# A change to a kernel

A Trainium2 kernel in raw Bass. Each change is traced through the code before it is run; then its result is given, and at the end why.

## The inputs

From the reference program:

~~~python
kernel_name = 'mk_sandwich_d2_jaxref_r8_4a3301'
~~~

The reference program's inputs, by name, type and shape:

~~~text
L0_attn_x: float32 [2, 1024, 128]
L0_attn_Wq: float32 [512, 128]
L0_attn_Wk: float32 [512, 128]
L0_attn_Wv: float32 [1024, 128]
L0_ffn_gate_w: float32 [8, 128]
L0_ffn_w1: float32 [8, 128, 128]
L0_ffn_b1: float32 [8, 128]
L0_ffn_w2: float32 [8, 128, 128]
L0_ffn_b2: float32 [8, 128]
L0_ffn_w3: float32 [8, 128, 128]
L0_ffn_b3: float32 [8, 128]
L0_ffn_sw1: float32 [256, 128]
L0_ffn_sw2: float32 [256, 128]
L0_ffn_sw3: float32 [128, 256]
L1_attn_Wq: float32 [128, 128]
L1_attn_bq: float32 [128]
L1_attn_Wk: float32 [128, 128]
L1_attn_bk: float32 [128]
L1_attn_Wv: float32 [128, 128]
L1_attn_bv: float32 [128]
L1_attn_Wo: float32 [128, 128]
L1_attn_bo: float32 [128]
L1_ffn_wqkv: float32 [2, 128, 1536]
L1_ffn_q_scale: float32 [2, 64]
L1_ffn_k_scale: float32 [2, 64]
L1_ffn_wo: float32 [2, 512, 128]
L1_ffn_ln_g: float32 [2, 128]
L1_ffn_ln_b: float32 [2, 128]
L1_ffn_w1: float32 [2, 128, 682]
L1_ffn_b1: float32 [2, 682]
L1_ffn_w2: float32 [2, 341, 128]
L1_ffn_b2: float32 [2, 128]
~~~

## The kernel

This version passes the check below. Parts that the changes do not touch are left out, as marked.

~~~python
from contextlib import ExitStack
import concourse.bass as bass
from concourse import mybir
F32 = mybir.dt.float32
BF16 = mybir.dt.bfloat16
U32 = mybir.dt.uint32
U16 = mybir.dt.uint16
ALU = mybir.AluOpType
ACT = mybir.ActivationFunctionType
AX_X = mybir.AxisListType.X
P = 128
D = 128
BATCH, SEQ = 2, 1024
TOK = BATCH * SEQ
TILES = TOK // P
# ... lines 16 to 27 left out
DEPTH, H2, HD2, WIN = 2, 8, 64, 64
# ... lines 29 to 91 left out
SPREADS += [("ffn", l, b, g) for l in range(DEPTH) for b in range(BATCH) for g in range(HALF)]
# ... lines 93 to 113 left out
def build(nc, a, out):
    with ExitStack() as ctx:
# ... lines 116 to 119 left out
        x_sb = sb("x_sb", [P, TILES, D])
        xn = sb("xn", [P, TILES, D])
# ... lines 122 to 124 left out
        stats = sb("stats", [P, TILES, 6])
        mv = sb("mv", [P, TILES, 2])
        sd = sb("sd", [P, TILES])
        rstd = sb("rstd", [P, TILES])
        eps_c = sb("eps_c", [P, 1])
        tpre = sb("tpre", [P, 2])
        ps = ctx.enter_context(nc.psum_tensor("ps", [P, 8, CH], F32))
# ... lines 132 to 161 left out
        work2 = sb("work2", [P, DEPTH * 3 * INNER])
# ... lines 163 to 167 left out
        iota8 = sb("iota8", [P, TILES, E0])
# ... lines 169 to 175 left out
        gmax = sb("gmax", [P, TILES])
        gsum = sb("gsum", [P, TILES])
        top_i = sb("top_i", [P, TILES, E0], U32)
# ... lines 179 to 184 left out
        v_nat = sb("v_nat", [P, TILES, P])
# ... lines 186 to 209 left out
        w4qkv = work2[:, :].rearrange("p (l n) -> p l n", l=DEPTH)
        w4o = w0v[:, 0:4, :].rearrange("p s c -> p (s c)").rearrange("p (l n c) -> p l n c", l=DEPTH, c=P)
        b4 = sb("b4", [P, DEPTH, 9])
# ... lines 213 to 215 left out
        rot_c, at = carve(0, TILES, 2, HD2)
        rot_s, at = carve(at, TILES, 2, HD2)
# ... lines 218 to 220 left out
        hT, at = carve(at, WIN + TOK)
        gbuf, at = carve(at, 2, 3, CH)
        w4up, at = carve(at, DEPTH, 2 * HID)
        w4down, at = carve(at, DEPTH, 3, P)
        qk_scale, at = carve(at, DEPTH, 2, HD2)
# ... lines 226 to 242 left out
        d_va = pf[:, 5632:6656].rearrange("p (n c) -> p n c", n=2)
        d_vs = pf[:, 6656:7680].rearrange("p (n c) -> p n c", n=2)
# ... lines 245 to 333 left out
        s_c_pv = sem("s_c_pv")
        s_c_o = sem("s_c_o")
        s_c_back = sem("s_c_back")
        s_c_on = sem("s_c_on")
        s_c_onT = sem("s_c_onT")
        s_c_oT = sem("s_c_oT")
        s_c_bp = sem("s_c_bp")
        s_c_by = sem("s_c_by")
        s_c_y = sem("s_c_y")
        s_c_yc = sem("s_c_yc")
        s_ld_d = sem("s_ld_d")
        s_ld_r = sem("s_ld_r")
        s_d_qkp = sem("s_d_qkp")
        s_d_vp = sem("s_d_vp")
        s_d_m = sem("s_d_m")
        s_d_sq = sem("s_d_sq")
        s_d_ss = sem("s_d_ss")
        s_d_cl = sem("s_d_cl")
        s_d_rn = sem("s_d_rn")
        s_d_add = sem("s_d_add")
        s_d_kq = sem("s_d_kq")
        s_d_qkt = sem("s_d_qkt")
        s_d_qT = sem("s_d_qT")
        s_d_kT = sem("s_d_kT")
        s_d_v = sem("s_d_v")
        s_d_addk = sem("s_d_addk")
        s_d_vs = sem("s_d_vs")
        s_d_s = sem("s_d_s")
        s_d_nm = sem("s_d_nm")
        s_d_nm8 = sem("s_d_nm8")
        s_d_e = sem("s_d_e")
        s_d_rr = sem("s_d_rr")
        s_d_p = sem("s_d_p")
        s_d_pt = sem("s_d_pt")
        s_d_pT = sem("s_d_pT")
        s_d_pTa = sem("s_d_pTa")
        s_d_o = sem("s_d_o")
        s_d_oT = sem("s_d_oT")
        s_d_w = sem("s_d_w")
        s_d_z = sem("s_d_z")
        s_f_hT = sem("s_f_hT")
        s_d_hT = sem("s_d_hT")
        s_f_hp = sem("s_f_hp")
        s_f_xn = sem("s_f_xn")
        s_f_xp = sem("s_f_xp")
        s_f_yT = sem("s_f_yT")
        s_f_g = sem("s_f_g")
        s_f_a = sem("s_f_a")
        s_f_ge = sem("s_f_ge")
        s_f_u = sem("s_f_u")
        s_f_y = sem("s_f_y")
        s_f_z = sem("s_f_z")
# ... lines 386 to 391 stand in the diff
                sp.dma_start(x_sb[:, b * QT:(b + 1) * QT, :],
                             a["L0_attn_x"][b].rearrange("(t p) d -> p t d", p=P)).then_inc(s_ld_x[b], 16)
            load_x(0)
            sp.dma_start(ident[:, :], a["c_ident"]).then_inc(s_ld_w0, 16)
            sp.dma_start(wnat[:, 0:4, :], a["L0_attn_Wq"].rearrange("(n p) d -> p n d", p=P)).then_inc(s_ld_w0, 16)
            sp.dma_start(wnat[:, 4:8, :], a["L0_attn_Wk"].rearrange("(n p) d -> p n d", p=P)).then_inc(s_ld_w0, 16)
            sp.dma_start(wnat[:, 8:16, :], a["L0_attn_Wv"].rearrange("(n p) d -> p n d", p=P)).then_inc(s_ld_wv, 16)
            load_x(1)
            for i, w in enumerate(("L0_ffn_w1", "L0_ffn_w2", "L0_ffn_w3")):
                sp.dma_start(fnat[:, 8 * i:8 * i + 8, :], a[w].rearrange("e h d -> h e d")).then_inc(s_ld_f, 16)
            sp.dma_start(fnat[:, 24:26, :], a["L0_ffn_sw1"].rearrange("(n p) d -> p n d", p=P)).then_inc(s_ld_f, 16)
            sp.dma_start(fnat[:, 26:28, :], a["L0_ffn_sw2"].rearrange("(n p) d -> p n d", p=P)).then_inc(s_ld_f, 16)
            sp.dma_start(fnat[:, 28:30, :], a["L0_ffn_sw3"].rearrange("d (n i) -> d n i", n=2)).then_inc(s_ld_f, 16)
            for i, w in enumerate(("L0_ffn_gate_w", "L0_ffn_b1", "L0_ffn_b2", "L0_ffn_b3")):
                sp.dma_start(gnat[8 * i:8 * i + 8, :], a[w]).then_inc(s_ld_f, 16)
            sp.dma_start(sel_f[:, :, :, :], a["c_sel"]).then_inc(s_ld_f, 16)
            sp.dma_start(iota8[:, :, :], a["c_iota8"]).then_inc(s_ld_f, 16)
            for i, w in enumerate(("L1_attn_Wq", "L1_attn_Wk", "L1_attn_Wv", "L1_attn_Wo")):
                sp.dma_start(nat3[:, i, :], a[w]).then_inc(s_ld_c, 16)
            for i, w in enumerate(("L1_attn_bq", "L1_attn_bk")):
                for g in range(GROUPS):
                    r = 4 * HD1 * g
                    sp.dma_start(b3n[r:r + 4 * HD1, i:i + 1], a[w][r:r + 4 * HD1].rearrange("(j e) -> e j", j=4),
                                 allow_slow_non_contiguous=True).then_inc(s_ld_c, 16)
            sp.dma_start(b3n[:, 2:3], a["L1_attn_bv"].rearrange("(d o) -> d o", o=1)).then_inc(s_ld_c, 16)
            sp.dma_start(rel[:, :], a["c_rel"]).then_inc(s_ld_c, 16)
            sp.dma_start(c_mask[:, :].bitcast(U16), a["c_cmask"]).then_inc(s_ld_c, 16)
            sp.dma_start(b3o[:, :], a["L1_attn_bo"].rearrange("(d o) -> d o", o=1)).then_inc(s_ld_c, 16)
            def c_store(b):
                for w in range(2):
                    sp.wait_ge(s_c_r2, 2 * b + w + 1)
                    sp.dma_start(scr[w, :, b, :, :].rearrange("n p c -> p n c"), c_part[b][:, w, :, :])\
                      .then_inc(s_c_scr, 16)
            def c_stack(s):
                g, b, buf = s % GROUPS, s // GROUPS, s % 3
                heads = slice(4 * HD1 * g, 4 * HD1 * (g + 1))
                sp.dma_start(c_q2[buf][0:FAR, :, :].bitcast(U16), a["c_far"][0, g, 0:FAR]).then_inc(s_c_stack[buf], 16)
                sp.dma_start(c_k2[buf][0:FAR, :, :].bitcast(U16), a["c_far"][1, g, 0:FAR]).then_inc(s_c_stack[buf], 16)
                sp.dma_start(c_k2[buf][SHALLOW:DEEP, :, :].bitcast(U16), a["c_far"][1, g, FAR:FAR + 3])\
                  .then_inc(s_c_stack[buf], 16)
                for part, times in enumerate((3, 3, 2)):
                    r = FAR + 24 * part
                    q = scr[0, part, b, heads, :].rearrange("(e j) n -> e (j n)", j=4)
                    k = scr[1, 0:times, b, heads, :].rearrange("t (e j) n -> t e (j n)", j=4)
                    sp.dma_start(c_q2[buf][r:r + HD1 * times, :, :].rearrange("p j n -> p (j n)"),
                                 q.unsqueeze(0).to_broadcast([times, HD1, 4 * SEQ])).then_inc(s_c_stack[buf], 16)
                    sp.dma_start(c_k2[buf][r:r + HD1 * times, :, :].rearrange("p j n -> p (j n)"), k)\
                      .then_inc(s_c_stack[buf], 16)
            c_store(0)
            sp.wait_ge(s_c_scr, 32)
            c_stack(0)
            c_stack(1)
            for s in range(SEQS):
                sp.wait_ge(s_c_split, 4 * (s + 1))
                sp.dma_start(m_scr[s % 2].rearrange("n p c -> p n c"), c_np[:, :, :]).then_inc(s_c_mout, 16)
                sp.wait_ge(s_c_mout, 16 * (s + 1))
                sp.dma_start(c_q2[s % 3][SHALLOW:DEEP, :, :],
                             m_scr[s % 2].rearrange("n (j t) c -> n j (t c)", j=4)).then_inc(s_c_mrow, 16)
                if s == 0:
                    sp.wait_ge(s_e_x2, UNITS_B)
                    c_stack(2)
                    c_store(1)
                    sp.wait_ge(s_c_scr, 64)
                if 1 <= s and s + 2 < SEQS:
                    sp.wait_ge(s_c_turned, NPARTS * s)
                    c_stack(s + 2)
                if s == 1:
                    sp.wait_ge(s_ld_z, 1)
                    sp.dma_start(w4qkv[:, :, :], a["L1_ffn_wqkv"].rearrange("l d n -> d l n")).then_inc(s_ld_d, 16)
                    sp.dma_start(w4o, a["L1_ffn_wo"].rearrange("l (n p) d -> p l n d", p=P)).then_inc(s_ld_d, 16)
            sp.wait_ge(s_y2, 1)
            sp.dma_start(base_c, a["c_rotc"].rearrange("(t p) n d -> p t n d", p=P)).then_inc(s_ld_r, 16)
            sp.dma_start(base_s, a["c_rots"].rearrange("(t p) n d -> p t n d", p=P)).then_inc(s_ld_r, 16)
            sp.dma_start(mask_f, a["c_mask"]).then_inc(s_ld_r, 16)
            sp.dma_start(w4up[:, :, :], a["L1_ffn_w1"].rearrange("l d n -> d l n")).then_inc(s_ld_d, 16)
            for l in range(DEPTH):
                for m, (r, n) in enumerate(M1):
                    sp.dma_start(w4down[0:n, l, m, :], a["L1_ffn_w2"][l, r:r + n, :]).then_inc(s_ld_d, 16)
                    for part in range(2):
                        sp.dma_start(b4[0:n, l, 3 * part + m:3 * part + m + 1],
                                     a["L1_ffn_b1"][l, HID * part + r:HID * part + r + n]
                                     .rearrange("(d o) -> d o", o=1)).then_inc(s_ld_d, 16)
                for m, w in enumerate(("L1_ffn_b2", "L1_ffn_ln_g", "L1_ffn_ln_b")):
# ... lines 475 to 480 stand in the diff
                    sp.dma_start(out[b, g * CH:(g + 1) * CH].rearrange("(t p) d -> p t d", p=P),
# ... lines 482 to 489 stand in the diff
        def _(pe):
            def norm_in(k):
                for g in range(NCH):
                    pe.wait_ge(s_xn, NCH * k + g + 1)
                    for i in range(4):
                        ins = pe.transpose(ps[:, g, i * P:(i + 1) * P], xn[:, 4 * g + i, :], ident[:, :])
                    ins.then_inc(s_xTp, 1)
            def norm_out(k, src=yT):
                for g in range(NCH):
                    for i in range(4):
                        t = 4 * g + i
                        ins = pe.transpose(ps[:, g, i * P:(i + 1) * P], src[:, t * P:(t + 1) * P], ident[:, :])
                    ins.then_inc(s_yp, 1)
            def half_in(k, b, g, bank):
                pe.wait_ge(s_xn, group_no(k, b, g))
                for i in range(4):
                    ins = pe.transpose(ps[:, bank, i * P:(i + 1) * P], xn[:, QT * b + 4 * g + i, :], ident[:, :])
                ins.then_inc(s_xTp, 1)
            def half_out(k, b, g, bank, src=yT):
                for i in range(4):
                    t = QT * b + 4 * g + i
                    ins = pe.transpose(ps[:, bank, i * P:(i + 1) * P], src[:, t * P:(t + 1) * P], ident[:, :])
                ins.then_inc(s_yp, 1)
            def turn_w0(g):
                for i in range(4):
                    ins = pe.transpose(ps[:, 4 + g, i * P:(i + 1) * P], wnat[:, 4 * g + i, :], ident[:, :])
                ins.then_inc(s_w0p, 1)
            def turn_f(g):
                if g == 0:
                    pe.wait_ge(s_ld_f, 16 * 12)
                    pe.wait_ge(s_a_v1, 1)
                elif g == 7:
                    pe.wait_ge(s_ft, g)
                    pe.wait_ge(s_a_oadd, 4)
                else:
                    pe.wait_ge(s_ft, g)
                if g == 8:
                    ins = pe.transpose(ps[:, 7, 0:STRIP], gnat[:, :], ident[0:STRIP, 0:STRIP])
                else:
                    for i in range(min(4, 30 - 4 * g)):
                        ins = pe.transpose(ps[:, 7, i * P:(i + 1) * P], fnat[:, 4 * g + i, :], ident[:, :])
                ins.then_inc(s_fp, 1)
            def a_proj_q(m):
                b, p = m // PAIRS, m % PAIRS
                for n in range(2):
                    ins = pe.matmul(ps[:, n, :], w0q[:, p, :], xT[:, b * SEQ + n * CH:b * SEQ + (n + 1) * CH],
                                    start=True, stop=True)
                ins.then_inc(s_a_projq, 1)
            def a_proj_k(m):
                b, p = m // PAIRS, m % PAIRS
                for n in range(2):
                    ins = pe.matmul(ps[:, 2 + n, :], w0k[:, p, :], xT[:, b * SEQ + n * CH:b * SEQ + (n + 1) * CH],
# ... lines 542 to 950 left out
                    c_project(1, ((1, 1),))
                if u == 20:
                    c_project_v(1)
                if u == UNITS + 2:
                    pe.wait_ge(s_c_fl, 8)
                    pe.wait_ge(s_c_v, 4)
                if u % UNITS == 1 and 1 <= u // UNITS <= SEQS:
                    c_turn_max(u // UNITS - 1)
                for c in range(DONE[u], DONE[u + 1]):
                    c_turned(c)
                    kt = ended(c - 2)
                    if kt is not None:
                        c_weigh((c - 2) // NPARTS, kt)
                    if c >= NPARTS and c % NPARTS == 5:
                        c_turn_out(c // NPARTS - 1)
                    if c == NPARTS * (SEQS - 1) + 20:
                        c_join(0)
                        c_join(1)
            c_weigh(SEQS - 1, QT - 2)
            c_weigh(SEQS - 1, QT - 1)
            c_turn_out(SEQS - 1)
            c_join(2)
            c_join(3)
            pe.wait_ge(s_c_yc, NCH)
            norm_out(2)
            norm_in(3)
            pe.wait_ge(s_d_init, 1)
            def proj_qk(l, t):
                    n, par = TILES * l + t, t % 2
                    pe.wait_ge(s_d_hT, NCH * l + t // 4 + 1)
                    if exists(t, -1):
                        pe.wait_ge(s_d_m, n)
                        pe.wait_ge(s_d_sq, n)
                    for i in range(2):
                        ins = pe.matmul(ps[:, i, :], hT[:, WIN + t * P:WIN + (t + 1) * P], w4qkv[:, l, i * INNER:(i + 1) * INNER],
                                        start=True, stop=True)
                    ins.then_inc(s_d_qkp, 1)
            def step(l, t, piece=None):
                    n, par = TILES * l + t, t % 2
                    if exists(t, 0):
                        pe.wait_ge(s_d_kq, n + 1)
                        if exists(t, -2):
                            pe.wait_ge(s_d_pTa, n - 1)
                            pe.wait_ge(s_d_pT, n - 1)
                        for i in range(2 * 4):
                            ins = pe.transpose(ps[:, 4 + i // 4, (i % 4) * P:(i % 4 + 1) * P],
                                               d_kq[par][:, i * P:(i + 1) * P], ident[:, :])
                        ins.then_inc(s_d_qkt, 1)
                    if exists(t, 0):
                        if exists(t, -2):
                            pe.wait_ge(s_d_z, n - 1)
                        if exists(t, -1):
# ... lines 1003 to 1010 stand in the diff
                        for i in range(2):
# ... lines 1012 to 1017 stand in the diff
                            pe.matmul(o[0:WIN, 0:WIN], d_qT[r:r + HD2, m, 0:WIN], d_kT[r:r + HD2, par, m, 0:WIN],
                                      start=False, stop=False, skip_group_check=True)
                            pe.matmul(o[0:WIN, WIN:P], d_qT[r:r + HD2, m, 0:WIN], d_kT[r:r + HD2, 1 - par, m, WIN:P],
                                      start=False, stop=False, skip_group_check=True)
                            ins = pe.matmul(o[WIN:P, :], d_qT[r:r + HD2, m, WIN:P], d_kT[r:r + HD2, par, m, :],
                                            start=False, stop=True, skip_group_check=True)
                        ins.then_inc(s_d_s, 1)
                    if piece:
                        piece()
                    if exists(t, -1):
                        pe.wait_ge(s_d_p, n)
                        for h in range(H2):
                            ins = pe.transpose(ps[:, 4 + h // 4, (h % 4) * P:(h % 4 + 1) * P],
                                               d_p[:, 1 - par, h, :], ident[:, :])
                        ins.then_inc(s_d_pt, 1)
                    if exists(t, -2):
                        pe.wait_ge(s_d_oT, n - 1)
                        if exists(t, 0):
                            pe.wait_ge(s_d_v, n + 1)
                        elif t == TILES + 1:
                            pe.wait_ge(s_d_z, n - 1)
                        for m in range(4):
                            ins = pe.matmul(ps[:, 3, 0:P], w4o[:, l, m, :], d_o[:, par, m, :],
                                            start=(m == 0), stop=(m == 3))
                        ins.then_inc(s_d_w, 1)
                    if exists(t, 3):
                        proj_qk(l, t + 3)
# ... lines 1045 to 1052 stand in the diff
                        for h in range(H2):
                            r, m = HD2 * (h % 2), h // 2
                            for i, v in enumerate((d_vs, d_va)):
                                ins = pe.matmul(ps[r:r + HD2, 2, m * P + i * WIN:m * P + (i + 1) * WIN],
                                                v[:, 1 - par, h * HD2:(h + 1) * HD2],
                                                d_pT[:, 4 * (h % 2) + m, i * WIN:(i + 1) * WIN], start=True, stop=True,
                                                skip_group_check=True)
                        ins.then_inc(s_d_o, 1)
            def ffn_in(l, c, bank):
                pe.wait_ge(s_f_hT, NCH * l + c + 1)
                for i in range(4):
                    t = 4 * c + i
                    ins = pe.transpose(ps[:, bank, i * P:(i + 1) * P], hT[:, WIN + t * P:WIN + (t + 1) * P],
                                       ident[:, :])
                ins.then_inc(s_f_hp, 1)
            def ffn_turn(l, c, bank):
                pe.wait_ge(s_f_xn, NCH * l + c + 1)
                for i in range(4):
                    ins = pe.transpose(ps[:, bank, i * P:(i + 1) * P], xn[:, 4 * c + i, :], ident[:, :])
                ins.then_inc(s_f_xp, 1)
            def up(l, j):
                c, m = j // 3, j % 3
                r, n = M1[m]
                gate_bank, up_bank = ring(j)
                x = yT[:, c * CH:(c + 1) * CH]
                pe.wait_ge(s_f_yT, NCH * l + (c + 1 if j else 2))
                if j == 1:
                    pe.wait_ge(s_d_e, TILES * (l + 1))
                if j == 3:
                    pe.wait_ge(s_d_z, TILES * (l + 1) + 1)
                if j >= 4:
                    pe.wait_ge(s_f_u, 3 * NCH * l + j - 1)
                pe.matmul(ps[0:n, gate_bank, :], w4up[:, l, HID + r:HID + r + n], x, start=True, stop=True)\
                  .then_inc(s_f_g, 1)
                pe.matmul(ps[0:n, up_bank, :], w4up[:, l, r:r + n], x, start=True, stop=True).then_inc(s_f_a, 1)
            def down(l, c):
                for m, (r, n) in enumerate(M1):
                    pe.wait_ge(s_f_u, 3 * NCH * l + 3 * c + m + 1)
                    if m == 0 and c >= 2:
                        pe.wait_ge(s_f_z, NCH * l + c - 1)
                    ins = pe.matmul(ps[:, 6 + c % 2, :], w4down[0:n, l, m, :], gbuf[0:n, c % 2, m, :],
                                    start=(m == 0), stop=(m == 2))
                ins.then_inc(s_f_y, 1)
            def last_out(c):
                pe.wait_ge(s_f_z, NCH + c + 1)
                if c >= 2:
                    pe.wait_ge(s_yn, group_no(3, c // 2 - 1, c % 2))
                half_out(3, c // 2, c % 2, c % 2, xT)
            for l in range(DEPTH):
                last = l == DEPTH - 1
                if l == 0:
                    proj_qk(l, 0)
                    proj_qk(l, 1)
# ... lines 1106 to 1110 left out
                pe.wait_ge(s_d_m, TILES * (l + 1))
                pe.wait_ge(s_d_sq, TILES * (l + 1))
# ... lines 1113 to 1155 left out
        def _(dve):
            ch = Chain(dve, s_dve)
            def normalise_stats(n, src):
                for t in range(TILES):
                    ch.link(dve.bn_stats(stats[:, t, :], src(t)))
                ch.settle()
                for t in range(TILES):
# ... lines 1163 to 1166 left out
            def norm_in(k):
# ... lines 1168 to 1172 left out
                for t in range(TILES):
# ... lines 1174 to 1177 left out
            def norm_out(k):
# ... lines 1179 to 1183 left out
                for t in range(TILES):
# ... lines 1185 to 1289 left out
            def gate_part(b, r):
# ... lines 1291 to 1295 left out
                else:
                    dve.sem_inc(s_G, 1)
# ... lines 1298 to 1514 left out
            ch.link(dve.memset(d_vs[:, 0, :], 0.0))
            ch.link(dve.memset(d_kT[:, :, :, :], 0.0))
            dve.wait_ge(s_ld_r, 16 * 3)
            ch.link(dve.tensor_copy(mask_b, mask_f[:, 1:2, :].to_broadcast([P, TILES, P])))
            ch.settle()
            for b in range(BATCH):
                ch.link(dve.tensor_copy(mask_b[:, b * QT, :], mask_f[:, 0, :]))
            ch.settle()
            dve.wait_ge(s_ld_d, 16 * 31)
            dve.wait_ge(s_xT, NCH * 4)
            dve.sem_inc(s_d_z, 1)
            dve.sem_inc(s_d_init, 1)
            def shift(c, done):
                o, n = c * CH, 1 - c % 2
                dve.tensor_copy(hT[0:64, WIN + o:WIN + o + CH], xT[0:64, o:o + CH])
                dve.tensor_copy(hT[64:P, WIN + o + n:WIN + o + CH], xT[64:P, o + n - 1:o + CH - 1]).then_inc(done, 1)
            def tables(l, b):
                sc, t0 = qk_scale[:, l, :, :], b * QT
                for n in range(2):
                    ch.link(dve.tensor_tensor(rot_c[:, t0:t0 + QT, n, :], base_c[:, :, n, :],
                                              sc[:, n:n + 1, :].to_broadcast([P, QT, HD2]), ALU.mult))
                    for half in range(2):
                        d, e = 32 * half, 32 * (1 - half)
                        ch.link(dve.tensor_tensor(rot_s[:, t0:t0 + QT, n, d:d + 32], base_s[:, :, n, d:d + 32],
                                                  sc[:, n:n + 1, e:e + 32].to_broadcast([P, QT, 32]), ALU.mult))
            def rotate(l, t, between=None):
                    n, par = TILES * l + t, t % 2
                    qk = ps[:, 0:2, :].rearrange("p n (h d) -> p n h d", d=HD2)
                    mA = d_mA[:, par, :].rearrange("p (n h d) -> p n h d", n=2, d=HD2)
                    mB = d_mB[:, par, :].rearrange("p (n h d) -> p n h d", n=2, d=HD2)
                    def heads(v):
                        return v.rearrange("p t n d -> p n t d").to_broadcast([P, 2, H2, v.shape[3]])
                    dve.wait_ge(s_d_qkp, n + 1)
                    if exists(t, -2):
                        dve.wait_ge(s_d_add, n - 1)
                    dve.tensor_tensor(mA, qk, heads(rot_c[:, t:t + 1, :, :]), ALU.mult)
                    if between:
                        between()
                    for d, e in ((0, 32), (32, 0)):
                        ins = dve.tensor_tensor(mB[:, :, :, d:d + 32], qk[:, :, :, e:e + 32],
                                                heads(rot_s[:, t:t + 1, :, d:d + 32]), ALU.mult)
                    ins.then_inc(s_d_m, 1)
            def add_keys(l, t):
                    n, par = TILES * l + t, t % 2
                    if exists(t, -2):
                        dve.wait_ge(s_d_qkt, n - 1)
                    dve.wait_ge(s_d_m, n + 1)
                    dve.tensor_tensor(d_kq[par][:, INNER:2 * INNER], d_mA[:, par, INNER:2 * INNER],
                                      d_mB[:, par, INNER:2 * INNER], ALU.add).then_inc(s_d_addk, 1)
            def norms(l, t):
                    n, par = TILES * l + t, t % 2
                    dve.wait_ge(s_d_sq, n + 1)
                    dve.tensor_reduce(ss[:, par, :], d_sq[:, par, :].rearrange("p (h d) -> p h d", d=HD2),
                                      AX_X, ALU.add).then_inc(s_d_ss, 1)
                    dve.wait_ge(s_d_ss, n + 1)
                    dve.tensor_scalar(ss[:, par, :], ss[:, par, :], 1e-24, None, ALU.max).then_inc(s_d_cl, 1)
            def step(l, t, piece=None):
                    n, par = TILES * l + t, t % 2
# ... lines 1573 to 1580 stand in the diff
                                          AX_X, ALU.max).then_inc(s_d_nm, 1)
                        dve.wait_ge(s_d_nm, n + 1)
                        dve.scalar_tensor_tensor(out=d_nm8[:, par, :].rearrange("p (c m) -> p c m", c=2),
                                                 in0=d_nm[:, par, :].rearrange("p (c m) -> p c m", c=2), scalar=-1.0,
                                                 in1=d_rn[:, par, 0:H2].rearrange("p (m c) -> p c m", c=2),
                                                 op0=ALU.mult, op1=ALU.mult).then_inc(s_d_nm8, 1)
                    if exists(t, -1):
# ... lines 1588 to 1593 stand in the diff
                        dve.tensor_tensor(z, ps[:, 3, 0:P], z, ALU.add).then_inc(s_d_z, 1)
                    if exists(t, 2):
                        norms(l, t + 2)
                    if piece:
# ... lines 1598 to 1614 stand in the diff
                half_stats("ffn", l, b, g, lambda i: ps[:, c % 2, i * P:(i + 1) * P])
                half_aggr(b, g)
            def ffn_xn(l, c):
                b, g = c // HALF, c % HALF
                dve.wait_ge(s_rs, 2 * spread_no("ffn", l, b, g))
                for i in range(4):
                    t = 4 * c + i
                    ins = dve.tensor_scalar(xn[:, t, :], ps[:, c % 2, i * P:(i + 1) * P], mv[:, t, 0:1],
                                            rstd[:, t:t + 1], ALU.subtract, ALU.mult)
                ins.then_inc(s_f_xn, 1)
            def gated(l, j):
                c, m = j // 3, j % 3
                k, n = 3 * NCH * l + j, M1[m][1]
                dve.wait_ge(s_f_a, k + 1)
                dve.wait_ge(s_f_ge, k + 1)
                dve.scalar_tensor_tensor(out=gbuf[0:n, c % 2, m, :], in0=ps[0:n, ring(j)[1], :],
                                         scalar=b4[0:n, l, m:m + 1], in1=gbuf[0:n, c % 2, m, :],
                                         op0=ALU.add, op1=ALU.mult).then_inc(s_f_u, 1)
            def add_down(l, c):
                dve.wait_ge(s_f_y, NCH * l + c + 1)
                z = xT[:, c * CH:(c + 1) * CH]
                dve.scalar_tensor_tensor(out=z, in0=ps[:, 6 + c % 2, :], scalar=b4[:, l, 6:7], in1=z,
                                         op0=ALU.add, op1=ALU.add).then_inc(s_f_z, 1)
            def next_shift(l, c):
                dve.wait_ge(s_f_z, NCH * l + c + 1)
                shift(c, s_d_hT)
            def last_stats(c):
                out_stats(3, c // 2, c % 2, c % 2)
                half_aggr(c // 2, c % 2)
            def last_norm(c):
                half_norm(3, c // 2, c % 2, c % 2, spread_no("out", 3, c // 2, c % 2))
            for c in range(NCH):
                shift(c, s_d_hT)
            tables(0, 0)
            tables(0, 1)
            ch.settle()
            rotate(0, 0)
            add_keys(0, 0)
            norms(0, 0)
            rotate(0, 1)
            add_keys(0, 1)
            norms(0, 1)
            rotate(0, 2)
            for l in range(DEPTH):
                last = l == DEPTH - 1
                for t in range(12):
                    step(l, t)
                step(l, 12, lambda: shift(0, s_f_hT))
                step(l, 13, lambda: shift(1, s_f_hT))
                def first_stats():
                    ffn_stats(l, 0)
                    ffn_stats(l, 1)
# ... lines 1667 to 1669 left out
                step(l, 15, lambda: shift(2, s_f_hT))
# ... lines 1671 to 1674 left out
                dve.wait_ge(s_d_z, TILES * (l + 1) + 1)
                shift(3, s_f_hT)
# ... lines 1677 to 1701 left out
                else:
                    add_keys(l + 1, 0)
# ... lines 1704 to 1717 left out
                else:
                    rotate(l + 1, 1)
                    add_down(l, 3)
                    add_keys(l + 1, 1)
# ... lines 1722 to 1728 left out
        def _(act):
            def norm_in(k):
                act.wait_ge(s_var, (1, 0, 0, 3)[k])
                act.activation(sd[:, :], mv[:, :, 1], ACT.Sqrt, bias=eps_c[:, 0:1]).then_inc(s_sd, 1)
                for g in range(NCH):
                    act.wait_ge(s_xTp, NCH * k + g + 1)
                    act.copy(xT[:, g * CH:(g + 1) * CH], ps[:, g, :]).then_inc(s_xT, 1)
# ... lines 1736 to 1738 left out
            def half_in(k, b, g, bank):
                act.wait_ge(s_xTp, group_no(k, b, g))
                act.copy(xT[:, b * SEQ + g * CH:b * SEQ + (g + 1) * CH], ps[:, bank, :]).then_inc(s_xT, 1)
# ... lines 1742 to 1744 left out
            def turned_g(b, g, bank):
                act.wait_ge(s_gTp, HALF * b + g + 1)
                act.copy(gT[:, b * SEQ + g * CH:b * SEQ + (g + 1) * CH], ps[0:STRIP, bank, :]).then_inc(s_gT, 1)
            def turned_f(g):
                act.wait_ge(s_fp, g + 1)
                src = ps[:, 7, :]
                if g < 6:
                    slot = (0, 2, 1)[g // 2]
                    act.copy(fT[:, 4 * (g % 2):4 * (g % 2) + 4, slot, :],
                             src.rearrange("p (n c) -> p n c", n=4)).then_inc(s_ft, 1)
                elif g < 8:
                    n = (4, 2)[g - 6]
                    act.copy(swT[:, 4 * (g - 6):4 * (g - 6) + n, :],
                             src[:, 0:n * P].rearrange("p (n c) -> p n c", n=n)).then_inc(s_ft, 1)
                else:
                    act.copy(gateT[:, :], src[:, 0:E0])
                    act.copy(fb[:, :, :], src[:, E0:4 * E0].rearrange("p (n e) -> p e n", n=3)).then_inc(s_ft, 1)
# ... lines 1762 to 1765 left out
            for n, w in enumerate((w0q, w0k)):
                act.wait_ge(s_w0p, n + 1)
                act.copy(w[:, :, :], ps[:, 4 + n, :].rearrange("p (n c) -> p n c", n=PAIRS)).then_inc(s_w0a, 1)
            half_in(0, 0, 0, 0)
            half_in(0, 0, 1, 1)
            def a_evac_q(m):
                act.wait_ge(s_a_projq, m + 1)
                act.copy(q_st[:, :].rearrange("p (n c) -> p n c", n=2), ps[:, 0:2, :]).then_inc(s_a_q, 1)
            def a_evac_v(m):
                act.wait_ge(s_a_projv0, m + 1)
                act.copy(a_v[m % 2][:, 0:4, :].rearrange("p (n k) c -> p n (k c)", n=2), (ps[:, 0:2, :] if m else ps[:, 4:6, :])).then_inc(s_a_v0, 1)
# ... lines 1777 to 1784 left out
            def copy_out(m, u):
                act.wait_ge(s_a_trans, 2 * (NU * m + u) + 1)
                c, q = u // 4, (u // 2 % 2) * P
                act.copy(a_pT[:, c % 2, u % 2, 0:4, q:q + P],
# ... lines 1789 to 1833 left out
            def shared_out(c):
                act.wait_ge(s_sh_z, c + 1)
                act.copy(yT[:, c * CH:(c + 1) * CH], ps[:, 4, :]).then_inc(s_sh_y, 1)
            def mask(k):
# ... lines 1838 to 1840 left out
                act.copy(e_mask[:, k % 2, :], ps[:, 1, :]).then_inc(s_e_mask, 1)
# ... lines 1842 to 1856 left out
            def c_part0(b, w):
                act.wait_ge(s_c_fl, 4 * b + 2 * w + 2)
                act.copy(c_part[b][:, w, 0, :], c_fl[b][w]).then_inc(s_c_p0, 1)
            def c_part1(b, w):
                act.wait_ge(s_c_r1, 2 * b + w + 1)
                act.copy(c_part[b][:, w, 1, :], c_fl[b][w]).then_inc(s_c_p1, 1)
            def c_value(b, g):
                act.wait_ge(s_c_projv, 2 * b + g + 1)
                act.copy(v_nat[:, QT * b + 4 * g:QT * b + 4 * g + 4, :].rearrange("p k c -> p (k c)"), ps[:, 5 + g, :])\
# ... lines 1866 to 1930 left out
                act.wait_ge(s_c_turned, c + 1)
                act.activation(c_p[:, kt % 2, j0:j0 + heads, q0 - kt * P:q0 - kt * P + n],
                               ps[:, 4 + c % 2, 0:heads * n].rearrange("p (h n) -> p h n", n=n), ACT.Exp)\
                   .then_inc(s_c_exp, 1)
            def c_out(s):
                if s >= 1:
                    act.wait_ge(s_c_back, s)
                for bank in range(2):
                    act.wait_ge(s_c_pv, QT * s + 4 * bank + 4)
                    act.copy(c_o[:, bank * CH:(bank + 1) * CH], ps[:, 6 + bank, :]).then_inc(s_c_o, 1)
            def c_join(c):
                act.wait_ge(s_c_onT, c + 1)
                act.copy(c_oT[:, c * CH:(c + 1) * CH], ps[:, c % 2, :]).then_inc(s_c_oT, 1)
                act.wait_ge(s_c_y, c + 1)
                act.activation(yT[:, c * CH:(c + 1) * CH], ps[:, 2 + c % 2, :], ACT.Identity,
                               bias=bias_y[:, 0:1]).then_inc(s_c_yc, 1)
            for u in range(SLOTS):
                if u % UNITS == 1 and 1 <= u // UNITS <= SEQS:
                    c_negate(u // UNITS - 1)
                for c in range(DONE[u], DONE[u + 1]):
                    c_soft(c)
                    if c >= NPARTS and c % NPARTS == 3:
                        c_out(c // NPARTS - 1)
                    if c == NPARTS * (SEQS - 1) + 20:
                        c_join(0)
                        c_join(1)
            c_out(SEQS - 1)
            c_join(2)
            c_join(3)
            act.wait_ge(s_c_yc, NCH)
            act.sem_inc(s_y2, 1)
            norm_out(2)
            norm_in(3)
            def square(l, t):
                    n, par = TILES * l + t, t % 2
                    if exists(t, -2):
                        act.wait_ge(s_d_ss, n - 1)
                    act.wait_ge(s_d_m, n + 1)
                    act.activation(d_sq[:, par, :], ps[:, 0:2, :].rearrange("p n c -> p (n c)"), ACT.Square)\
                       .then_inc(s_d_sq, 1)
            def step(l, t, piece=None):
                    n, par = TILES * l + t, t % 2
                    if exists(t, 0):
                        act.wait_ge(s_d_qkt, n + 1)
                        act.copy(d_qT, ps[:, 4, :].rearrange("p (m c) -> p m c", m=4)).then_inc(s_d_qT, 1)
                        act.copy(d_kT[:, par, :, :], ps[:, 5, :].rearrange("p (m c) -> p m c", m=4))\
                           .then_inc(s_d_kT, 1)
                    if exists(t, -2):
                        act.wait_ge(s_d_o, n - 1)
                        act.copy(d_o[:, par, :, :], ps[:, 2, :].rearrange("p (m c) -> p m c", m=4))\
                           .then_inc(s_d_oT, 1)
                    if piece:
# ... lines 1983 to 1992 stand in the diff
                        act.wait_ge(s_d_pt, n)
                        act.copy(d_pT[:, 0:4, :].rearrange("p h c -> p (h c)"), ps[:, 4, :]).then_inc(s_d_pTa, 1)
                    if exists(t, 0):
                        act.wait_ge(s_d_nm8, n + 1)
                        for h in range(H2):
                            hd = 2 * (h % 4) + h // 4
                            ins = act.activation(d_p[:, par, h, :], ps[:, 6 + h // 4, (h % 4) * P:(h % 4 + 1) * P],
                                                 ACT.Exp, bias=d_nm8[:, par, h:h + 1],
                                                 scale=d_rn[:, par, hd:hd + 1],
                                                 accum_out=d_sum[:, par, h:h + 1])
                        ins.then_inc(s_d_e, 1)
            def ffn_yT(l, c):
                act.wait_ge(s_f_xp, NCH * l + c + 1)
                act.activation(yT[:, c * CH:(c + 1) * CH], ps[:, c % 2, :], ACT.Identity,
                               bias=b4[:, l, 8:9], scale=b4[:, l, 7:8]).then_inc(s_f_yT, 1)
            def gelu(l, j):
                c, m = j // 3, j % 3
                n = M1[m][1]
                act.wait_ge(s_f_g, 3 * NCH * l + j + 1)
                if c >= 2:
                    act.wait_ge(s_f_y, NCH * l + c - 1)
                act.activation(gbuf[0:n, c % 2, m, :], ps[0:n, ring(j)[0], :], ACT.Gelu,
                               bias=b4[0:n, l, 3 + m:4 + m]).then_inc(s_f_ge, 1)
            for l in range(DEPTH):
                if l == 0:
                    for t in range(2):
                        square(l, t)
                for t in range(15):
                    step(l, t)
                def both_yT():
                    ffn_yT(l, 0)
                    ffn_yT(l, 1)
                step(l, 15, both_yT)
                step(l, 16, lambda: gelu(l, 0))
                gelu(l, 1)
                step(l, 17)
                for j in range(2, 3 * NCH):
                    gelu(l, j)
                    if j == 4:
                        ffn_yT(l, 2)
                    if j == 6:
                        ffn_yT(l, 3)
                    if l + 1 < DEPTH:
                        if j == 9:
                            square(l + 1, 0)
                if l + 1 < DEPTH:
                    square(l + 1, 1)
                    act.activation(tpre[:, 1:2], eps_c[:, 0:1], ACT.Exp)
        @block.gpsimd
        def _(pool):
            def norm_out(k):
                for g in range(NCH):
# ... lines 2045 to 2074 left out
            pool.sem_inc(s_e_y, 2)
# ... lines 2076 to 2156 left out
            def add_queries(l, t):
                    n, par = TILES * l + t, t % 2
                    kq = d_kq[par]
                    pool.wait_ge(s_d_m, n + 1)
                    if exists(t, -2):
# ... lines 2162 to 2164 left out
            def unit_norm(l, t):
                    n, par = TILES * l + t, t % 2
# ... lines 2167 to 2174 left out
            def step(l, t):
                    n, par = TILES * l + t, t % 2
# ... lines 2177 to 2180 left out
                    if exists(t, 2):
                        unit_norm(l, t + 2)
                    if exists(t, 3):
# ... lines 2184 to 2191 left out
            for l in range(DEPTH):
                for t in range(TILES):
# ... lines 2194 to 2199 left out
                if l + 1 < DEPTH:
# ... lines 2201 to 2204 left out
def _constants():
# ... lines 2206 to 2211 left out
    c["c_iota8"] = np.ascontiguousarray(np.broadcast_to(np.arange(E0, dtype=f), (P, TILES, E0)))
# ... lines 2213 to 2238 left out
    scale = np.power(base[None, :], ((pos - SEQ // 2) / f(WIN // 2))[:, None])
# ... lines 2240 to 2244 left out
    seen = (q % WIN <= k) & (k <= q % WIN + WIN)
    first = seen & ~((q < WIN) & (k < WIN))
    swap = lambda m: np.where(q < WIN, np.roll(m, WIN, axis=1), m)
# ... lines 2248 to 2298 left out
~~~

## The check

Each version is built for the chip and then run in the instruction-level simulator with its race detector on. The run must end, and the outputs must be finite and agree with the reference within bounds. A version can fail by a data race, a semaphore race, a deadlock, NaN or inf, wrong values, a read of memory that it has not written, or a refusal by the build. The simulator fills memory that was never written with NaN and refuses most reads of bytes that still belong to an earlier tile.

## Change 1, to the kernel above

~~~diff
--- before.py
+++ after.py
@@ -386,6 +386,10 @@
         s_d_init = sem("s_d_init")
         STACK = 16 * 9
         block = ctx.enter_context(nc.Block())
+        def exists(t, shift):
+            return 0 <= t + shift < TILES
+        def shifted(n):
+            return 16 * (2 * n - (n + TILES - 1) // TILES)
         @block.sync
         def _(sp):
             def load_x(b):
@@ -475,6 +479,17 @@
                     sp.dma_start(b4[:, l, 6 + m:7 + m], a[w][l].rearrange("(d o) -> d o", o=1)).then_inc(s_ld_d, 16)
                 for m, w in enumerate(("L1_ffn_q_scale", "L1_ffn_k_scale")):
                     sp.dma_start(qk_scale[:, l, m, :], a[w][l].partition_broadcast(P)).then_inc(s_ld_d, 16)
+            for l in range(DEPTH):
+                for t in range(TILES):
+                    n, par = TILES * l + t, t % 2
+                    sp.wait_ge(s_d_v, n + 1)
+                    if exists(t, -2):
+                        sp.wait_ge(s_d_o, n - 1)
+                    if n:
+                        sp.wait_ge(s_d_vs, shifted(n))
+                    sp.dma_start(d_vs[0:WIN, par, :], d_va[0:WIN, par, :]).then_inc(s_d_vs, 16)
+                    if exists(t, -1):
+                        sp.dma_start(d_vs[WIN:P, par, :], d_va[WIN:P, 1 - par, :]).then_inc(s_d_vs, 16)
             for b in range(BATCH):
                 for g in range(HALF):
                     sp.wait_ge(s_res, group_no(3, b, g))
@@ -482,8 +497,6 @@
                                  x_sb[:, tiles_of(b, g), :]).then_inc(s_out, 16)
             sp.wait_ge(s_out, 16 * NCH)
         NU = 2 * QT
-        def exists(t, shift):
-            return 0 <= t + shift < TILES
         def ring(j):
             return (0, 1) if j == 0 else (6, 7) if j == 1 else (4, 5) if j % 2 == 0 else (2, 3)
         @block.tensor
@@ -1003,8 +1016,6 @@
                             pe.wait_ge(s_d_v, n)
                         pe.matmul(ps[:, 3, :], hT[:, WIN + t * P:WIN + (t + 1) * P], w4qkv[:, l, 2 * INNER:3 * INNER],
                                   start=True, stop=True).then_inc(s_d_vp, 1)
-                        pe.wait_ge(s_d_qT, n + 1)
-                        pe.wait_ge(s_d_kT, n + 1)
                     if exists(t, 0):
                         if exists(t, -1):
                             pe.wait_ge(s_d_e, n)
@@ -1012,6 +1023,8 @@
                             pe.matmul(ps[:, 6 + i, :].rearrange("p (h c) -> p h c", c=P), ident_b[:, :],
                                       mask_b[:, t:t + 1, :].to_broadcast([P, 4, P]),
                                       start=True, stop=False, skip_group_check=True)
+                        pe.wait_ge(s_d_qT, n + 1)
+                        pe.wait_ge(s_d_kT, n + 1)
                         for h in range(H2):
                             r, m = HD2 * (h % 2), h // 2
                             o = ps[:, 6 + h % 2, m * P:(m + 1) * P]
@@ -1045,8 +1058,7 @@
                     if exists(t, -1):
                         pe.wait_ge(s_d_pTa, n)
                         pe.wait_ge(s_d_pT, n)
-                        if exists(t, -2):
-                            pe.wait_ge(s_d_vs, n)
+                        pe.wait_ge(s_d_vs, shifted(n))
                         pe.wait_ge(s_d_v, n)
                         if exists(t, -2):
                             pe.wait_ge(s_d_oT, n - 1)
@@ -1573,8 +1585,6 @@
                     def inverse():
                         dve.wait_ge(s_d_e, n + 1)
                         dve.reciprocal(d_rr[:, par, :], d_sum[:, par, :]).then_inc(s_d_rr, 1)
-                    if t == 0:
-                        add_keys(l, 2)
                     if exists(t, 0):
                         dve.wait_ge(s_d_s, n + 1)
                         dve.tensor_reduce(d_nm[:, par, :], ps[:, 6:8, :].rearrange("p n (h c) -> p (n h) c", c=P),
@@ -1588,6 +1598,8 @@
                         dve.wait_ge(s_d_pt, n)
                         dve.tensor_copy(d_pT[:, 4:8, :].rearrange("p h c -> p (h c)"), ps[:, 5, :])\
                            .then_inc(s_d_pT, 1)
+                    if exists(t, 2):
+                        add_keys(l, t + 2)
                     if exists(t, -2):
                         dve.wait_ge(s_d_w, n - 1)
                         z = xT[:, (t - 2) * P:(t - 1) * P]
@@ -1598,17 +1610,8 @@
                         piece()
                     if exists(t, 3):
                         rotate(l, t + 3, inverse)
-                        add_keys(l, t + 3)
                     elif exists(t, 0):
                         inverse()
-                    if exists(t, 0):
-                        if exists(t, -1):
-                            dve.wait_ge(s_d_v, n)
-                            if exists(t, -2):
-                                dve.wait_ge(s_d_o, n - 1)
-                            dve.tensor_copy(d_vs[WIN:P, par, :], d_va[WIN:P, 1 - par, :]).then_inc(s_d_vs, 1)
-                        else:
-                            dve.sem_inc(s_d_vs, 1)
             def ffn_stats(l, c):
                 b, g = c // HALF, c % HALF
                 dve.wait_ge(s_f_hp, NCH * l + c + 1)
@@ -1983,10 +1986,11 @@
                         piece()
                     if exists(t, 0):
                         act.wait_ge(s_d_vp, n + 1)
-                        if exists(t, -1):
-                            act.wait_ge(s_d_vs, n)
-                        act.copy(d_va[:, par, :], ps[:, 3, :])
-                        act.copy(d_vs[0:WIN, par, :], ps[0:WIN, 3, :]).then_inc(s_d_v, 1)
+                        if n >= 2:
+                            act.wait_ge(s_d_vs, shifted(n))
+                        if exists(t, -2):
+                            act.wait_ge(s_d_o, n - 1)
+                        act.copy(d_va[:, par, :], ps[:, 3, :]).then_inc(s_d_v, 1)
                     if exists(t, 2):
                         square(l, t + 2)
                     if exists(t, -1):
~~~

### Trace

1. Hunks in order.
- Before the sync block: `exists` moves up and `shifted(n) = 16*(2n - (n+15)//16)` is new.
- sync: a loop over 2 layers × 16 tiles waits on `s_d_v`, `s_d_o`, `s_d_vs`. It copies `d_va` to `d_vs` with one or two DMAs, each +16 on `s_d_vs`.
- Old `exists` is removed.
- tensor: the `s_d_qT`/`s_d_kT` waits move from before to after the mask matmuls into banks 6 and 7.
- tensor: the `s_d_vs` wait becomes `shifted(n)`, now also at t=1.
- vector: `add_keys` for t+3 (and the extra `add_keys(l, 2)`) becomes `add_keys(l, t + 2)` after the `d_pT` copy. The `d_vs` copy and its `s_d_v`, `s_d_o` waits go.
- scalar: the copy into `d_vs[0:WIN]` goes; waits on `s_d_vs` and `s_d_o` precede the `d_va` copy, which now carries `s_d_v`.

2. Does `shifted` match the DMA count? Tile 0 of a layer issues one DMA, the others two. After n tiles the count is 2n minus the number of t=0 tiles. n=1: 16. n=2: 48. n=16: 16·31=496. n=17: 16·(34−2)=512. n=32: 16·62=992. All agree with the loop.

3. Can a later DMA's partial increments satisfy a wait? The Trainium skill's DMA page warns that two DMAs sharing a semaphore can fill each other's counts. Before tile n the queue executes `sp.wait_ge(s_d_vs, shifted(n))`, so every earlier DMA has landed in full. The two DMAs of tile n do share the count, but the only thresholds are `shifted` values, which need both in full. The 32 between 16 and 48 is never waited for.

4. Read after write on the DMA sources. Tile n reads `d_va[0:64, par]` of tile n and `d_va[64:128, 1-par]` of tile n−1. `sp.wait_ge(s_d_v, n + 1)` follows the scalar copy of tile n, and `s_d_v` counts one per tile, so tile n−1 is covered. The scalar copy writes all 128 partitions. Both views are slices of `pf`, so there is no cast on this hardware queue.

5. Overwriting `d_va[par]` at scalar step n. Old readers are DMA n−2 (low half), DMA n−1 (high half of tile n−2) and the tensor engine's value matmul on tile n−2, in its step n−1.
- Middle trip n=9: `shifted(9)`=16·(18−1)=272 covers DMAs of tiles 0..8, and `s_d_o`≥8 covers the matmul of step 8.
- n=0,1: first use, no wait needed.
- n=16 (t=0): 496 is waited for. The `s_d_o` wait is skipped, but step 17 of layer 0 on this engine waited for `s_d_o`≥16. n=17 is the same, with 512.

6. Overwriting `d_vs[par]` by DMA. The old reader is the value matmul on tile n−2, which makes `s_d_o` n−1, and the sync queue waits for that at t≥2. At n=16 it has no `s_d_o` wait. It waits `s_d_v`≥17, made by the scalar engine after that engine passed `s_d_o`≥16, so the order carries over. The earlier DMA to the same bytes is closed by step 3.

7. High half at t=0: no DMA writes `d_vs[64:128, 0]`. In layer 0 it holds zero from `memset(d_vs[:, 0, :], 0.0)`. That memset precedes `s_d_init`, which the tensor engine waits for before any projection and so before `s_d_v`=1. In layer 1 it holds finite values of tile 14. The old code also issued only a semaphore increment there, so these bytes do not change in meaning.

8. Tensor read: step t uses `d_vs[:, 1 - par]`, tile n−1, after `shifted(n)`, which includes exactly tile n−1's DMAs. t=1: 16. t=16 in layer 0: 496. t=17 has no value matmul.

9. Cycle through the DMA? Scalar step n waits for DMA n−1, which needs `s_d_v` n and `s_d_o` n−2. The latter comes from tensor step n−2, which needs DMA n−3. Scalar step n also waits `s_d_o` n−1, which it already did at `if exists(t, -2)` above. The chain strictly descends. The sync queue has finished all loads before this loop, and its output stores come afterwards, so nothing is starved.

10. Moved `qT`/`kT` waits. The QK matmuls still come after them. The mask matmuls read `ident_b` and `mask_b`, ready by `s_d_init`. Banks 6 and 7 at t≥1 are free by `s_d_e` n: the exponentials waited `s_d_nm8`, which follows the reduce of both banks.

At t=0 in layer 1 the last reader of bank 7 is `add_down(0, 3)`. Did the moved waits protect it? `s_d_kT`=17 needs the scalar engine past `square(1, 1)`, hence `s_d_m`≥18, which comes from `rotate(l + 1, 1)`, before `add_down(l, 3)` on the vector queue. So those waits never ordered that read. What does lies in lines 1106 to 1110, left out and unchanged. At t=0 in layer 0 the vector engine's last reads of banks 6 and 7 precede `s_d_init`, which the tensor engine waits for. Before the `d_p` transposes overwrite banks 4 and 5, the `qT`/`kT` waits still come first.

11. `add_keys` coverage: tiles 0 and 1 before the steps, then t+2 for t=0..13, giving 2..15, each once per layer. At t=5, tile 7 (n'=7) waits `s_d_qkt`≥6, which the step's `s_d_s`≥6 already implies, and `s_d_m`≥8, from `rotate(l, 7)` in step 4. `rotate(l, 8)` then writes `d_mA[0]`; the earlier key reader of slot 0 is `add_keys(6)`, in step 4 on the same in-order queue, with semaphore waits between.

12. Deadlock through gpsimd? Most of lines 2162 to 2191 are left out. Since the tensor engine waits for `s_d_kq`, gpsimd likely waits somewhere for `s_d_addk`. Suppose its step t blocks on tile t+3, now added in vector step t+1. That step needs `s_d_s` n+2 (keys of tile t+1, earlier) and `s_d_pt` n+1, thus `s_d_p` of tile t. The lines before `if exists(t, 2)` are the likely place of that product, ahead of the block. At step 0, `add_keys(2)` needs only tile 0's scores. No cycle appears in printed lines.

13. Waits removed with the vector copy: `s_d_v` n and `s_d_o` n−1. Did `d_pT[:, 4:8]` lean on them? Step t's copy waits `s_d_pt` n, whose transposes follow step t−1's value matmul; the PSUM page has matmuls complete in program order. Bank 3 is guarded by `pe.wait_ge(s_d_v, n + 1)` before the output matmul, and the one remaining scalar copy carries that increment.

14. No fault follows from the printed lines. The riskiest new access is the DMA into `d_vs[par]`, closed by `sp.wait_ge(s_d_o, n - 1)` and, at layer starts, by `s_d_v`. The residual risk is the hidden gpsimd order against the later `add_keys`. The forecast is a pass.

Verdict before the run: it passes the check (chance of passing: 83 in 100).

### Result

The version passed the check. It also gave the right result on a Trainium2 chip.

## Why change 1 passed

A near version failed with a semaphore race:

~~~text
SemaphoreRace: PE (I-5954) waits for semaphore $218 s_d_vs >= 16, which can be met by SP (I-243) (incremented it to 16) and also by SP (I-246) (incremented it to 48): on hardware the wait may pass after either.
~~~

From that version to this one:

~~~diff
--- before.py
+++ after.py
@@ -486,4 +486,6 @@
                     if exists(t, -2):
                         sp.wait_ge(s_d_o, n - 1)
+                    if n:
+                        sp.wait_ge(s_d_vs, shifted(n))
                     sp.dma_start(d_vs[0:WIN, par, :], d_va[0:WIN, par, :]).then_inc(s_d_vs, 16)
                     if exists(t, -1):
~~~

The change could most easily break in the count on `s_d_vs`, now raised by DMAs. For each tile the sync queue issues one DMA (t=0) or two, each adding 16.

The tensor engine waits with `pe.wait_ge(s_d_vs, shifted(n))`, which is 16 at t=1 of layer 0. The near version lacked `if n:` and `sp.wait_ge(s_d_vs, shifted(n))`, so nothing on the sync queue held tile 1's two DMAs until tile 0's had landed. The message says that PE's wait for 16 can be met by I-243, to 16, and also by I-246, to 48. These are likely tile 0's DMA and tile 1's second one.

The rule is on the Trainium skill's DMA page: engines finish separately, so a later DMA's early increments can fill an earlier DMA's count. Message and page agree. PE could then have read `d_vs` of tile 0 half landed.

With the line in place, tile 1 is issued only after 16 has arrived. The two DMAs of one tile do share the count, but every threshold on it is a `shifted` value and needs every DMA of the tiles it counts in full: 16, 48, and so on to 992.

Reuse of the buffers is closed by `sp.wait_ge(s_d_o, n - 1)` for `d_vs`, and by the scalar engine's `shifted(n)` and `s_d_o` waits for `d_va`.

The trace in hindsight. The forecast was right, and step 3 decided it: it named the shared-semaphore hazard and the line that closes it, and the near version's message confirms both.

Step 7 has a false detail. It says the high half in layer 1 "holds finite values of tile 14". Tile 14's DMA wrote it, but its source `d_va[WIN:P, 1 - par, :]` with par 0 is slot 1, which holds tile 13.

Recounted, steps 2, 5 and 8 hold: `shifted` gives 16, 48, 496, 512 and 992 at n = 1, 2, 16, 17 and 32, and 272 at n = 9.

Step 12 guessed at gpsimd lines that are left out, and step 10 left one order to lines 1106 to 1110, which are left out too. The pass shows that neither fails in this run.

To carry over. When copies move to DMAs that count on one semaphore, check for each wait that every increment it does not count is ordered after the wait or after the increments it counts. Here the issuing queue's wait for the full earlier count, before each tile's DMAs, gives that order.
